# Rebalancing the last graphs' residual, statistics and normalisation among the Scalar, Pool and Vector engines at the kernel's tail

A Trainium2 kernel in raw Bass, reviewed for correctness before it was run.

## The reference

~~~python
import numpy as np
import jax
import jax.numpy as jnp
def _softmax(x, axis=-1):
    return jax.nn.softmax(x, axis=axis)
def _gelu(x):
    return jax.nn.gelu(x, approximate=True)
def _silu(x):
    return jax.nn.silu(x)
def _sigmoid(x):
    return jax.nn.sigmoid(x)
def _layernorm(x, axis=-1, eps=1e-05):
    m = jnp.mean(x, axis=axis, keepdims=True)
    v = jnp.var(x, axis=axis, keepdims=True)
    return (x - m) / jnp.sqrt(v + eps)
def _scatter_add(tgt, idx, src, axis=0):
    return tgt.at[idx].add(src)
def _segment_sum(src, seg, n):
    return jax.ops.segment_sum(src, seg, n)
kernel_name = 'mk_adj_resnorm_d2_adj_r2_f76ee5'
def setup_inputs(seed: int=0):
    np.random.seed(seed)
    _w = jnp.asarray
    def _rec_inputs():
        import jax
        import jax.numpy as jnp
        _gk = jax.random.key(seed)
        x = 7.22e-05 + 1 * jax.random.normal(jax.random.fold_in(_gk, 1), (16, 512, 128), jnp.float32)
        _w = (1.0 + jnp.arange(512, dtype=jnp.float32)) ** (-0.5)
        _w = _w / _w.mean()
        _pij = jnp.clip(0.015625 * _w[:, None] * _w[None, :], 0.0, 1.0)
        _a = jax.random.uniform(jax.random.fold_in(_gk, 2), (16, 512, 512)) < _pij
        _af = _a.astype(jnp.float32)
        adj = _af
        _nm = jnp.ones((16, 512), dtype=bool)
        nodemask = jnp.where(_nm, 1.0, 0.0).astype(jnp.float32)
        return (x, adj, nodemask)
    x, adj, nodemask = _rec_inputs()
    def _L0_gnn_setup():
        import jax, jax.numpy as jnp
        import numpy as np
        B, N, D, C, L = (64, 256, 128, 128, 5)
        EDGE_P = 0.02
        def _gru_cell(m, h, w_ih, w_hh, b_ih, b_hh):
            gi = m @ w_ih.T + b_ih
            gh = h @ w_hh.T + b_hh
            i_r, i_z, i_n = jnp.split(gi, 3, axis=-1)
            h_r, h_z, h_n = jnp.split(gh, 3, axis=-1)
            r = jax.nn.sigmoid(i_r + h_r)
            z = jax.nn.sigmoid(i_z + h_z)
            n = jnp.tanh(i_n + r * h_n)
            return (1.0 - z) * n + z * h
        key = jax.random.key(seed)
        ks = jax.random.split(key, 8)
        x = jax.random.normal(ks[0], (B, N, D), dtype=jnp.float32)
        adj = (jax.random.uniform(ks[1], (B, N, N)) < EDGE_P).astype(jnp.float32)
        mask = jnp.ones((B, N), dtype=jnp.float32)
        s = 1.0 / np.sqrt(C).astype(np.float32)
        weight = jax.random.uniform(ks[2], (L, C, C), minval=-s, maxval=s, dtype=jnp.float32)
        w_ih = jax.random.uniform(ks[3], (3 * C, C), minval=-s, maxval=s, dtype=jnp.float32)
        w_hh = jax.random.uniform(ks[4], (3 * C, C), minval=-s, maxval=s, dtype=jnp.float32)
        b_ih = jax.random.uniform(ks[5], (3 * C,), minval=-s, maxval=s, dtype=jnp.float32)
        b_hh = jax.random.uniform(ks[6], (3 * C,), minval=-s, maxval=s, dtype=jnp.float32)
        return dict(x=x, adj=adj, mask=mask, weight=weight, w_ih=w_ih, w_hh=w_hh, b_ih=b_ih, b_hh=b_hh)
    _L0_gnn_all = _L0_gnn_setup()
    _L0_gnn_in = {k: v for k, v in _L0_gnn_all.items() if k in ('weight', 'w_ih', 'w_hh', 'b_ih', 'b_hh')}
    del _L0_gnn_all
    def _L1_gnn_setup():
        import jax, jax.numpy as jnp
        import numpy as np
        GROUPS = [list(range(25)), [0, 1, 2, 3, 4, 5, 6, 7, 8], [0, 9, 10, 11, 12, 13, 14], [6, 7, 8, 12, 13, 14], [3, 4, 5, 9, 10, 11]]
        B, N, D_IN, D_HID = (4096, 25, 128, 256)
        def _graph_conv(x, adj, W, b):
            n = adj.shape[-1]
            A = adj + jnp.eye(n, dtype=adj.dtype)
            deg = jnp.sum(A, axis=-1)
            deg_safe = jnp.where(deg == 0, 1.0, deg)
            dinv = jnp.where(deg == 0, 0.0, deg_safe ** (-0.5))
            norm_adj = dinv[:, :, None] * A * dinv[:, None, :]
            support = jnp.einsum('bnd,de->bne', x, W)
            out = jnp.einsum('bnm,bme->bne', norm_adj, support) + b
            return jax.nn.relu(out)
        key = jax.random.key(seed)
        ks = jax.random.split(key, 7)
        s1 = float(np.sqrt(6.0 / (D_IN + D_HID)))
        s2 = float(np.sqrt(6.0 / (D_HID + D_IN)))
        return {'x': jax.random.normal(ks[0], (B, N, D_IN), dtype=jnp.float32), 'adj': jax.random.uniform(ks[1], (B, N, N), dtype=jnp.float32), 'W1': jax.random.uniform(ks[2], (5, D_IN, D_HID), jnp.float32, -s1, s1), 'b1': jnp.zeros((5, D_HID), dtype=jnp.float32), 'W2': jax.random.uniform(ks[3], (5, D_HID, D_IN), jnp.float32, -s2, s2), 'b2': jnp.zeros((5, D_IN), dtype=jnp.float32), 'fusion_w': jnp.ones((5,), dtype=jnp.float32)}
    _L1_gnn_all = _L1_gnn_setup()
    _L1_gnn_in = {k: v for k, v in _L1_gnn_all.items() if k in ('W1', 'b1', 'W2', 'b2', 'fusion_w')}
    del _L1_gnn_all
    return {'x': x, 'adj': adj, 'nodemask': nodemask, 'L0_gnn_weight': _L0_gnn_in['weight'], 'L0_gnn_w_ih': _L0_gnn_in['w_ih'], 'L0_gnn_w_hh': _L0_gnn_in['w_hh'], 'L0_gnn_b_ih': _L0_gnn_in['b_ih'], 'L0_gnn_b_hh': _L0_gnn_in['b_hh'], 'L1_gnn_W1': _L1_gnn_in['W1'], 'L1_gnn_b1': _L1_gnn_in['b1'], 'L1_gnn_W2': _L1_gnn_in['W2'], 'L1_gnn_b2': _L1_gnn_in['b2'], 'L1_gnn_fusion_w': _L1_gnn_in['fusion_w']}
def reference(x, adj, nodemask, L0_gnn_weight, L0_gnn_w_ih, L0_gnn_w_hh, L0_gnn_b_ih, L0_gnn_b_hh, L1_gnn_W1, L1_gnn_b1, L1_gnn_W2, L1_gnn_b2, L1_gnn_fusion_w):
    import jax
    import jax.numpy as jnp
    def _L0_gnn_ref(x, adj, mask, weight, w_ih, w_hh, b_ih, b_hh):
        import jax, jax.numpy as jnp
        import numpy as np
        B, N, D, C, L = (64, 256, 128, 128, 5)
        EDGE_P = 0.02
        def _gru_cell(m, h, w_ih, w_hh, b_ih, b_hh):
            gi = m @ w_ih.T + b_ih
            gh = h @ w_hh.T + b_hh
            i_r, i_z, i_n = jnp.split(gi, 3, axis=-1)
            h_r, h_z, h_n = jnp.split(gh, 3, axis=-1)
            r = jax.nn.sigmoid(i_r + h_r)
            z = jax.nn.sigmoid(i_z + h_z)
            n = jnp.tanh(i_n + r * h_n)
            return (1.0 - z) * n + z * h
        A = (adj != 0).astype(x.dtype)
        h = x
        for l in range(weight.shape[0]):
            m = jnp.einsum('bnd,de->bne', h, weight[l])
            agg = jnp.einsum('bij,bid->bjd', A, m)
            h = _gru_cell(agg, h, w_ih, w_hh, b_ih, b_hh)
        return h * mask[..., None]
    def _L1_gnn_ref(x, adj, W1, b1, W2, b2, fusion_w):
        import jax, jax.numpy as jnp
        import numpy as np
        GROUPS = [list(range(25)), [0, 1, 2, 3, 4, 5, 6, 7, 8], [0, 9, 10, 11, 12, 13, 14], [6, 7, 8, 12, 13, 14], [3, 4, 5, 9, 10, 11]]
        B, N, D_IN, D_HID = (4096, 25, 128, 256)
        def _graph_conv(x, adj, W, b):
            n = adj.shape[-1]
            A = adj + jnp.eye(n, dtype=adj.dtype)
            deg = jnp.sum(A, axis=-1)
            deg_safe = jnp.where(deg == 0, 1.0, deg)
            dinv = jnp.where(deg == 0, 0.0, deg_safe ** (-0.5))
            norm_adj = dinv[:, :, None] * A * dinv[:, None, :]
            support = jnp.einsum('bnd,de->bne', x, W)
            out = jnp.einsum('bnm,bme->bne', norm_adj, support) + b
            return jax.nn.relu(out)
        norm_w = jax.nn.softmax(fusion_w)
        fused = jnp.zeros_like(x)
        for g, idx_list in enumerate(GROUPS):
            idx = jnp.asarray(idx_list)
            x_g = x[:, idx, :]
            adj_g = adj[:, idx][:, :, idx]
            h = _graph_conv(x_g, adj_g, W1[g], b1[g])
            out_g = _graph_conv(h, adj_g, W2[g], b2[g])
            fused = fused.at[:, idx, :].add(norm_w[g] * out_g)
        return fused
    x = _layernorm(x + _L0_gnn_ref(x, adj, nodemask, L0_gnn_weight, L0_gnn_w_ih, L0_gnn_w_hh, L0_gnn_b_ih, L0_gnn_b_hh), axis=-1)
    x = _layernorm(x + _L1_gnn_ref(x, adj, L1_gnn_W1, L1_gnn_b1, L1_gnn_W2, L1_gnn_b2, L1_gnn_fusion_w), axis=-1)
    return x
_drawn_inputs = setup_inputs
def setup_inputs(seed=0):
    import zlib
    import numpy as np
    out = dict(_drawn_inputs(seed))
    spreads = {'L1_gnn_b1': (0.0, 0.8), 'L1_gnn_b2': (0.0, 2.0), 'L1_gnn_fusion_w': (1.0, 0.6)}
    factors = {'L1_gnn_W1': 3.957, 'L1_gnn_W2': 3.175}
    for name, (base, spread) in spreads.items():
        noise = np.random.default_rng([zlib.crc32(name.encode()), seed]).standard_normal(out[name].shape)
        drawn = base * np.exp(spread * noise) if base else spread * noise
        out[name] = jnp.asarray(drawn.astype(out[name].dtype))
    for name, factor in factors.items():
        out[name] = (out[name] * factor).astype(out[name].dtype)
    return out
~~~

## The kernel before

This version passed the check below.

Parts that the change does not touch are left out, as marked.

~~~python
from contextlib import ExitStack
from math import e as EULER
import concourse.bass as bass
from concourse import mybir
ALU = mybir.AluOpType
ACT = mybir.ActivationFunctionType
AX_X = mybir.AxisListType.X
F32 = mybir.dt.float32
F16 = mybir.dt.float16
F8 = mybir.dt.float8e4
U32 = mybir.dt.uint32
P = 128
B, N, D = 16, 512, 128
L = 5
NI = N // P
K = B * L
GROUPS = [list(range(25)), [0, 1, 2, 3, 4, 5, 6, 7, 8], [0, 9, 10, 11, 12, 13, 14],
          [6, 7, 8, 12, 13, 14], [3, 4, 5, 9, 10, 11]]
G = len(GROUPS)
HID = 256
NH = HID // P
Q = 4
S = P // Q
NC = B // Q
EPS = 1e-5
WARM_UP = 6
WSCALE = 1024.0
UNSCALE = 1.0 / WSCALE
ROUNDS = [(0, 1, 2, 3),
# ... lines 30 to 43 left out
GRAPH = [g for turn in ROUNDS for g in turn]
LAYER = [GRAPH[:t].count(g) for t, g in enumerate(GRAPH)]
STEP_OF = {(g, l): t for t, (g, l) in enumerate(zip(GRAPH, LAYER))}
FIRST = [STEP_OF[b, 0] for b in range(B)]
FINAL = [STEP_OF[b, L - 1] for b in range(B)]
PREV = [STEP_OF[g, l - 1] if l else None for g, l in zip(GRAPH, LAYER)]
BY_DMA = E0 = 12
SPLIT = [l < L - 1 or g < BY_DMA for g, l in zip(GRAPH, LAYER)]
KEPT = [sum(SPLIT[:t + 1]) for t in range(K)]
TURNED = [3 if b < BY_DMA else 1 for b in range(B)]
SCALED = [t + (3 if b < BY_DMA else 2) for b, t in enumerate(TURNED)]
NEW_LAYER = [LAYER.index(l) for l in range(L)]
assert len(GRAPH) == K and FIRST == sorted(FIRST) and FINAL == sorted(FINAL)
assert all(t - p >= 4 for t, p in enumerate(PREV) if p is not None)
SUMMED = {t: 1 if GRAPH[t] == 9 else 2 for t in FIRST[4:]}
CAST_AT = {4: 5, 5: 6, 6: 11, 7: 15, 8: 19, 9: 23, 10: 27, 11: 36, 12: 46, 13: 49, 14: 51, 15: 53}
LOAD_A_AT = {4: 3, 5: 4, 6: 8, 7: 12, 8: 16, 9: 20, 10: 24, 11: 31, 12: 39, 13: 43, 14: 47, 15: 50}
LOAD_X_AT = {4: 2, 5: 3, 6: 9, 7: 15, 8: 25, 9: 28, 10: 34, 11: 37, 12: 44, 13: 46, 14: 48, 15: 51}
# ... lines 62 to 64 left out
TAIL = NC - 1
SLOT = [Q * sum(len(m) for m in GROUPS[1:g]) for g in range(1, G + 1)]
PACK = SLOT[-1]
FULL = Q * len(GROUPS[0])
WIDE = FULL + PACK
BATCH_AT = {"prep": (62, 0), "A01": (64, 0), "A2": (71, 1), "B0": (72, 0), "B1": (72, 1), "S": (73, 0),
            "T": (73, 1), "D": (74, 0), "sum": (75, 0)}
BATCH_MM = {n: i + 1 for i, n in enumerate(("selt", "bdd", "A01", "A2", "B0a", "B0b", "B1a", "B1b", "Sa", "Sb",
                                            "Ta", "Tb", "Da", "Db", "sum"))}
BATCH_EA = {n: i + 1 for i, n in enumerate(("selt", "A01", "A2", "B0a", "B0b", "B1a", "B1b", "Sa", "Sb",
                                            "Ta", "Tb", "Db"))}
BATCH_GP = {n: i + 1 for i, n in enumerate(("zero", "sel", "ge", "le", "br", "bda", "row"))}
EARLY = K - 2
assert E0 == Q * TAIL
COLS_OF = [slice(S if t >= K - Q else 0, N) for t in range(K)]
ROWS_OF = [S if max(m) >= S // 2 else S // 2 for m in GROUPS]
BIAS_ROW = len(GROUPS[0])
assert BIAS_ROW < S
LAST_BIAS_ROW = P - S + BIAS_ROW
assert ROWS_OF == [S] + [S // 2] * (G - 1)
COL = [sum(Q * r for r in ROWS_OF[:g]) for g in range(G + 1)]
# ... lines 86 to 98 left out
def graph_net_kernel(nc, x, adj, nodemask, weight, w_ih, w_hh, b_ih, b_hh, W1, b1, W2, b2, fusion_w, out):
    ctx = ExitStack()
    with ctx:
        def sb(name, shape, dt):
            return ctx.enter_context(nc.sbuf_tensor(name, shape, dt))
        def pb(name, shape):
            return ctx.enter_context(nc.psum_tensor(name, shape, F32))
        def sem(name):
            return ctx.enter_context(nc.semaphore(name))
        A8 = sb("A8", [P, B, NI, N], F8)
        HT = sb("HT", [P, B, 2, N], F16)
        H = sb("H", [P, B, N], F32)
        AS = sb("AS", [P, 3, NI, N], F32)
        XS = sb("XS", [P, 3, NI, D], F32)
        XR = sb("XR", [P, 3, NI, D], F32)
        NAT = sb("NAT", [P, 2, 2, NI, D], F16)
        AG = sb("AG", [P, 2, 2, N], F16)
        Y = sb("Y", [P, 4, NI, D], F32)
        YM = sb("YM", [P, NI, D], F32)
        R = sb("R", [P, N], F32)
        Z = sb("Z", [P, N], F32)
        T = sb("T", [P, N], F32)
        ZH = sb("ZH", [P, N], F32)
        WC = sb("WC", [P, L, 2, 3, D], F16)
        WH = sb("WH", [P, 2, 3, D], F16)
        BRZ = sb("BRZ", [P, 2], F32)
        BHN = sb("BHN", [P, 1], F32)
        IDF = sb("IDF", [P, P], F32)
        I32 = sb("I32", [P, S], F32)
        rows_m, rows_i, rows_h, rows_1 = 0, B * NI, B * NI + 3, B * NI + 6
        ROWS = sb("ROWS", [rows_1 + G * NH, P], F32)
        COLS = sb("COLS", [P, rows_1 + G * NH], F32)
        MASK = COLS[:, 0:rows_i].rearrange("p (b i) -> p b i", b=B)
        BI = COLS[:, rows_i:rows_h]
        BH = COLS[:, rows_h:rows_1]
        B1 = COLS[:, rows_1:].rearrange("p (g j) -> p g j", g=G)
        ST = sb("ST", [P, NI, 6], F32)
        ZST = sb("ZST", [P, 6], F32)
        ZSTB = sb("ZSTB", [P, TAIL, 6], F32)
        MV = sb("MV", [P, 4 + NC, NI, 2], F32)
        VE = sb("VE", [P, 4 + NC, NI + 1], F32)
        RS = sb("RS", [P, 4 + NC, NI + 1], F32)
        NB = sb("NB", [P, 4, NI + 1], F32)
        NHALF = sb("NHALF", [P, G * NC], F32)
        ONE = sb("ONE", [P, 2], F32)
        BD = sb("BD", [P, G, NC, Q, S], F32)
        X1 = sb("X1", [P, NC, D], F32)
        CM = sb("CM", [P, G, S], F32)
        CMT = sb("CMT", [P, G, S], F32)
        FW = sb("FW", [P, G], F32)
        FX = sb("FX", [P, G], F32)
        EC = sb("EC", [P, G], F32)
        FS = sb("FS", [P, 4], F32)
        MS = sb("MS", [P, G], F32)
        DEG = sb("DEG", [P, 3, G * NC], F32)
        DG = [DEG[:, i, :] for i in range(3)]
        W1S = sb("W1S", [P, G, HID], F32)
        W2S = sb("W2S", [P, G, NH, D], F32)
        BDT = sb("BDT", [P, G, Q, S], F32)
        YT = sb("YT", [P, COL[G]], F32)
        H1 = sb("H1", [P, NH, G, P], F32)
        S2 = sb("S2", [P, G, D], F32)
        ZO = sb("ZO", [P, D], F32)
        scr = BD[:, :, :, :, :].rearrange("p g c q s -> p (g c q s)")
        WI = scr[:, 0:3 * D].rearrange("p (g e) -> p g e", g=3)
        WHS = scr[:, 3 * D:6 * D].rearrange("p (g e) -> p g e", g=3)
        WL = scr[:, 6 * D:11 * D].rearrange("p (l e) -> p l e", l=L)
        WT = scr[:, 11 * D:15 * D]
        WIT = WT[:, 0:3 * D]
        WLT = scr[:, 14 * D:19 * D].rearrange("p (l e) -> p l e", l=L)
        y_flat = Y[:, :, :, :].rearrange("p s i d -> p (s i d)")
        y_end = G * NC * S
        AM = y_flat[:, 0:y_end].rearrange("p (g c m) -> p g c m", g=G, c=NC)
        AT = y_flat[:, y_end:2 * y_end].rearrange("p (g c m) -> p g c m", g=G, c=NC)
        AB = y_flat[:, 2 * y_end:2 * y_end + NC * S].rearrange("p (c m) -> p c m", c=NC)
        AMF = y_flat[:, 0:y_end].rearrange("p (x m) -> p x m", m=S)
# ... lines 175 to 185 left out
        XE = as_flat[:, 0:D]
        RE = as_flat[:, D:2 * D]
        ZE = as_flat[:, 2 * D:3 * D]
        TE = as_flat[:, 3 * D:4 * D]
        ZHE = as_flat[:, 4 * D:5 * D]
        HE = as_flat[:, 5 * D:6 * D]
        YE = pA2[:, 0, 0:P]
        AGE = as_flat[:, 7 * D:8 * D].bitcast(F16).rearrange("p (h q n) -> p h q n", h=2, q=Q)
        HP = as_flat[:, 8 * D:9 * D].rearrange("p (q n) -> p q n", q=Q)
        ME = ONE[:, 1:2]
        def as_part(at, n):
            return as_flat[:, 9 * D + at:9 * D + at + n]
        YTB = as_part(0, TAIL * WIDE).rearrange("p (c x) -> p c x", c=TAIL)
        H1B = as_part(720, NH * TAIL * WIDE).rearrange("p (h c x) -> p h c x", h=NH, c=TAIL)
        STB = as_part(2160, TAIL * 2 * P).rearrange("p (c x) -> p c x", c=TAIL)
        S2B = as_part(2928, TAIL * 2 * D).rearrange("p (c j e) -> p c j e", c=TAIL, j=2)
        FUB = as_part(3696, TAIL * D).rearrange("p (c e) -> p c e", c=TAIL)
        BDD = as_part(4080, TAIL * P).rearrange("p (c x) -> p c x", c=TAIL)
        SELT = as_part(4464, P)
        BDA = as_part(2928, TAIL * WIDE).rearrange("p (c x) -> p c x", c=TAIL)
        SEL = as_part(720, P)
        GM = as_part(848, PACK)
        BR = as_part(976, PACK)
        RDB = as_part(0, TAIL * D)
# ... lines 210 to 213 left out
        LAST_BANKS = [pA2[:, 1, :], pC, pA2[:, 0, :], pC, pA2[:, 1, :], pR, pZ]
        LAST_PARTS = [slice(0, 3), slice(3, G)]
        FUT = pF[:, 0:D]
        BACK_BANKS = [pF] * (B - 1) + [pHN]
        AGC = pC[:, 0:S]
# ... lines 219 to 255 left out
        BD_STEPS = 4 + Q
# ... lines 257 to 274 left out
        t_v = sem("t_v")
        u_v = sem("u_v")
        n_a = sem("n_a")
        e_v = sem("e_v")
        h_v = sem("h_v")
        h_hi = sem("h_hi")
        h_lo = sem("h_lo")
        back_t = [sem(f"back_t{i}") for i in range(2)]
        f_sum = sem("f_sum")
        f_mm = sem("f_mm")
        f_ym = sem("f_ym")
        f_y = sem("f_y")
        f_st = sem("f_st")
        f_mv = sem("f_mv")
        f_var = sem("f_var")
        f_rs = sem("f_rs")
        z_p = sem("z_p")
        f_nb = sem("f_nb")
        f_sc = sem("f_sc")
        f_x1 = sem("f_x1")
        f_on = sem("f_on")
        f_dn = sem("f_dn")
        f_dv = sem("f_dv")
        c_mm = sem("c_mm")
        c_ea = sem("c_ea")
# ... lines 300 to 329 left out
        def _(sp):
# ... lines 331 to 337 left out
            def transpose(t):
# ... lines 339 to 344 left out
                else:
                    sp.wait_ge(ag_mm, t - 1)
                    if LAYER[t - 2] == 0 and t >= 4:
                        sp.wait_ge(turn[t % 2], 16 * ((t - 2) // 2))
                    sp.wait_ge(h_lo, KEPT[PREV[t]])
                    sp.dma_start_transpose(NAT[:, t % 2, :, :, :].rearrange("p h i d -> p (h i) d"),
                                           HT[:, b, :, :].rearrange("p h n -> p (h n)"))\
                        .then_inc(turn[t % 2], 16)
            def turn_back(b):
                sp.wait_ge(h_lo, KEPT[FINAL[b]])
                if b < 4:
                    sp.wait_ge(bd_p, BD_STEPS - 1)
                else:
                    sp.wait_ge(st_y[b % 4], 32 * (b // 4))
                sp.dma_start_transpose(y_halves(b).rearrange("p h i d -> p (h i) d"),
                                       HT[:, b, :, :].rearrange("p h n -> p (h n)")).then_inc(back_t[b % 2], 16)
            def store_y(b):
                if E0 <= b < B - 2:
                    sp.wait_ge(f_dn, b - E0 + 1)
                if b >= B - 2:
                    sp.wait_ge(f_dv, b - B + 3)
                if b == B - 1:
                    sp.dma_start(out[b, S:P, :], Y[S:P, b % 4, 0, :]).then_inc(st_y[b % 4], 16)
                sp.wait_ge(f_on, b + 1)
                if b < B - 1:
                    sp.dma_start(out[b, S:P, :], Y[S:P, b % 4, 0, :]).then_inc(st_y[b % 4], 16)
                sp.dma_start(out[b, P:N, :].rearrange("(i p) d -> p i d", p=P),
                             Y[:, b % 4, 1:NI, :]).then_inc(st_y[b % 4], 16)
            def store_z(c):
                sp.wait_ge(g_zo, 1)
                sp.dma_start(out[Q * c:Q * c + Q, 0:S, :], FUB[:, c, :]).then_inc(st_z, 16)
# ... lines 376 to 406 left out
            for slot in range(4):
                sp.wait_ge(st_y[slot], 32 * (B // 4))
            sp.wait_ge(st_z, 16 * NC)
        @block.gpsimd
        def _(pool):
# ... lines 412 to 430 left out
            def first_state(t):
# ... lines 432 to 435 left out
                else:
                    pool.wait_ge(turn[t % 2], 16 * (t // 2))
                g_.tensor_tensor(H[:, b, :], HT[:, b, 0, :], HT[:, b, 1, :], ALU.add).then_inc(hm, 1)
            def kept_share(k):
                b = GRAPH[k]
# ... lines 441 to 447 left out
            def halves(b):
                if b > 0:
                    pool.wait_ge(f_y, b)
                pool.wait_ge(back_t[b % 2], 16 * (b // 2 + 1))
                g_.tensor_tensor(YM[:, :, :], y_halves(b)[:, 0], y_halves(b)[:, 1], ALU.add).then_inc(f_sum, 1)
            def state_lo(k):
                b = GRAPH[k]
                pool.wait_ge(h_hi, KEPT[k])
                g_.tensor_tensor(HT[:, b, 1, :], H[:, b, :], HT[:, b, 0, :], ALU.subtract).then_inc(h_lo, 1)
            def residual(b):
                pool.wait_ge(f_ym, b + 1)
                if b >= 4:
                    pool.wait_ge(st_y[b % 4], 32 * (b // 4))
                pool.wait_ge(ld_xr[b % 3], 16 * (b // 3 + 1))
                g_.tensor_tensor(Y[:, b % 4, :, :], YM[:, :, :], XR[:, b % 3, :, :], ALU.add).then_inc(f_y, 1)
            def inverse_root(b):
                w = b % 4
                if b >= 4:
                    pool.wait_ge(f_on, b - 3)
                if b < E0:
                    pool.wait_ge(f_mv, b + 1)
                    g_.tensor_scalar(VE[:, w, 0:NI], MV[:, w, :, 1], 1.0 + EPS, EPS * EPS, ALU.mult, ALU.add)
                    g_.tensor_scalar(VE[:, w, NI:NI + 1], MV[:, w, 0:1, 1], EPS, None, ALU.add).then_inc(f_sc, 1)
                    pool.wait_ge(f_sc, 3 * b + 1)
                    g_.tensor_tensor(RS[:, w, :], VE[:, w, :], NHALF[:, 0:NI + 1], ALU.pow).then_inc(f_sc, 1)
# ... lines 473 to 483 left out
            def prepare_batch(k):
# ... lines 485 to 505 left out
                elif 59 <= k < 61:
# ... lines 507 to 512 left out
                    if g == G - 1:
                        last.then_inc(g_gp, 1)
                        pool.wait_ge(g_gp, BATCH_GP["bda"])
                        rows = BD[:, 0, 0:TAIL, :, 0:len(GROUPS[0])].rearrange("p c q n -> p (c q) n")
                        g_.tensor_scalar(rows, rows, IDF[:, BIAS_ROW:BIAS_ROW + 1], None, ALU.add).then_inc(g_gp, 1)
                elif k == 57:
                    for g in range(1, G):
# ... lines 520 to 545 left out
            def early_root():
                pool.wait_ge(e_var, 3)
                g_.tensor_tensor(RS[:, 4 + TAIL, 1:2], VE[:, 4 + TAIL, 1:2], NHALF[:, 0:1], ALU.pow).then_inc(e_rs, 1)
            def normalise(b, blocks):
                w = b % 4
                for i in blocks:
                    last = g_.tensor_scalar(Y[:, w, i, :], Y[:, w, i, :], MV[:, w, i, 0:1], RS[:, w, i:i + 1],
                                            ALU.subtract, ALU.mult)
                last.then_inc(f_dn, 1)
            links = [0]
            def link(ins):
# ... lines 557 to 612 left out
            for k in range(2, K):
# ... lines 614 to 638 left out
                        first_state(t)
                for b in range(B):
                    if k == FINAL[b] + TURNED[b] and b < B - 2:
                        residual(b)
                    if k == FINAL[b] + SCALED[b] - 1 and b < E0:
                        inverse_root(b)
                prepare(k)
                prepare_batch(k)
            assert links[0] == BD_STEPS - 1
            residual(B - 2)
            pool.wait_ge(f_nb, E0 + 2)
            normalise(E0, range(2))
            inverse_root(B - 2)
            normalise(E0 + 1, range(2))
            inverse_root(B - 1)
            pool.wait_ge(z_v, 3)
            g_.tensor_tensor(RS[:, 4 + TAIL, 0:1], VE[:, 4 + TAIL, 0:1], NHALF[:, 0:1], ALU.pow).then_inc(z_p, 1)
        @block.tensor
        def _(pe):
            mm = nc.tensor.matmul
            tr = nc.tensor.transpose
            pe.wait_ge(ident, 2)
            for _ in range(WARM_UP):
                mm(pHN[:, 0:P], IDF[:, :], IDF[:, :], start=True, stop=True)
            def transpose_x(t, bank):
                pe.wait_ge(ld_x[t], 16)
# ... lines 665 to 763 left out
            def early_back():
                pe.wait_ge(e_h, 2)
                tr(pA2[:, 0, 0:P], HE, IDF[:, :]).then_inc(e_tr, 1)
            def back(b):
                pe.wait_ge(h_v, FINAL[b] + 1)
                if b == BY_DMA:
# ... lines 770 to 774 left out
                elif b > BY_DMA:
                    pe.wait_ge(f_ym, b)
                for i in range(NI):
                    last = tr(BACK_BANKS[b][:, i * P:(i + 1) * P], H[:, b, i * P:(i + 1) * P], IDF[:, :])
                last.then_inc(f_mm, 1)
            def conv_a(c, bank):
                pe.wait_ge(ag_lo, K)
# ... lines 782 to 815 left out
            def batch(stage):
# ... lines 817 to 833 left out
                elif stage in ("B0", "B1"):
# ... lines 835 to 837 left out
                    if h == 0:
                        pe.wait_ge(f_ym, E0)
                    else:
                        pe.wait_ge(g_ea, BATCH_EA["B0b"])
# ... lines 842 to 923 left out
            for k in range(1, K):
# ... lines 925 to 941 left out
                if k == EARLY - 1:
                    early_aggregate()
                    back(E0)
                if k == EARLY:
                    early_back()
                    back(E0 + 1)
                gates_of_messages(k)
                if k <= 2:
                    aggregate(k + 1)
            back(B - 2)
            conv_b(1, LAST_BANKS[2])
            pe.wait_ge(c_ea, 2)
            conv_s(range(0, 3), LAST_BANKS[3])
            back(B - 1)
            pe.wait_ge(c_ea, 3)
            conv_s(range(3, G), LAST_BANKS[4])
            pe.wait_ge(f_ym, B - 1)
            mm(FUT, IDF[:, :], X1[:, TAIL, :], start=True, stop=False)
            pe.wait_ge(ld_m, 16 * Q)
            pe.wait_ge(sig_r, K)
            pe.wait_ge(c_ea, 4)
            conv_d(range(0, 3), LAST_BANKS[5])
            pe.wait_ge(sig_z, K)
            pe.wait_ge(c_ea, 5)
            conv_d(range(3, G), LAST_BANKS[6])
            pe.wait_ge(c_ea, 6)
            conv_sum(range(0, 3), FUT)
            pe.wait_ge(c_ea, 7)
            conv_sum(range(3, G), FUT)
        @block.scalar
        def _(act):
# ... lines 973 to 978 left out
            def load_weights(k):
# ... lines 980 to 993 left out
                if k == 59:
                    act.wait_ge(bd_p, BD_STEPS - 1)
                    fn(BDT[:, :, :, :].rearrange("p g q s -> p g (q s)"),
                       BD[:, :, TAIL, :, :].rearrange("p g q s -> p g (q s)"), ACT.Copy).then_inc(b2_v, 1)
                if k == EARLY - 12:
                    act.wait_ge(a_cast, 2 * (B - 1))
# ... lines 1000 to 1006 left out
            def load_xr(b):
                if b >= 3:
                    act.wait_ge(f_y, b - 2)
                act.dma_start(XR[:, b % 3, :, :], x[b, :, :].rearrange("(i p) d -> p i d", p=P)).then_inc(ld_xr[b % 3], 16)
            def natural_hi(t):
                b = GRAPH[t]
# ... lines 1013 to 1015 left out
                if t >= 4 and LAYER[t - 2] == 0:
                    act.wait_ge(turn[t % 2], 16 * ((t - 2) // 2))
                fn(NAT[:, t % 2, 0, :, :], XS[:, b % 3, :, :], ACT.Copy).then_inc(nat_hi, 1)
            def transposed_hi(t, bank):
                act.wait_ge(x_t, t + 1)
                fn(HT[:, t, 0, :], bank[:, :], ACT.Copy).then_inc(x_hi, 1)
            def merged_hi(l, bank):
                act.wait_ge(wc_mm, l + 1)
                fn(WC[:, l, 0, :, :].rearrange("p g d -> p (g d)"), bank[:, 0:3 * D], ACT.Copy,
                   scale=WSCALE).then_inc(wc_hi, 1)
            def aggregated_hi(k):
                act.wait_ge(ag_mm, k + 1)
                if k >= 2:
                    act.wait_ge(in_mm, k - 1)
                fn(AG[:, k % 2, 0, :], pA2[:, k % 2, :], ACT.Copy).then_inc(ag_hi, 1)
            def state_hi(k):
                act.wait_ge(h_v, k + 1)
                fn(HT[:, GRAPH[k], 0, :], H[:, GRAPH[k], :], ACT.Copy).then_inc(h_hi, 1)
            def reset_gate(k):
                act.wait_ge(r_mm, k + 1)
                if k > 0:
                    act.wait_ge(t_v, k)
                cs = COLS_OF[k]
                fn(R[:, cs], pR[:, cs], ACT.Sigmoid, bias=BRZ[:, 0:1], scale=UNSCALE).then_inc(sig_r, 1)
            def update_gate(k):
                act.wait_ge(z_mm, k + 1)
# ... lines 1042 to 1044 left out
                cs = COLS_OF[k]
                fn(Z[:, cs], pZ[:, cs], ACT.Sigmoid, bias=BRZ[:, 1:2], scale=UNSCALE).then_inc(sig_z, 1)
            def new_gate(k):
                act.wait_ge(u_v, k + 1)
                cs = COLS_OF[k]
                fn(pIN[:, cs], T[:, cs], ACT.Tanh, bias=BI[:, 2:3], scale=UNSCALE).then_inc(n_a, 1)
            def masked(b):
                act.wait_ge(f_mm, b - BY_DMA + 1)
                act.wait_ge(f_y, b)
                for i in range(NI):
                    last = fn(YM[:, i, :], BACK_BANKS[b][:, i * P:(i + 1) * P], ACT.Copy, scale=MASK[:, b, i:i + 1])
                last.then_inc(f_ym, 1)
            def early_hi():
                act.wait_ge(e_ac, 1)
                fn(AGE[:, 0, Q - 1, :], AGC, ACT.Copy).then_inc(e_hi, 1)
            def early_gate(out, bank, bias, done):
                act.wait_ge(e_mm, 1)
                fn(out, bank, ACT.Sigmoid, bias=bias, scale=UNSCALE).then_inc(done, 1)
            def early_new():
                act.wait_ge(e_t, 2)
                fn(pINE, TE, ACT.Tanh, bias=BI[:, 2:3], scale=UNSCALE).then_inc(e_n, 1)
            def normalise(b, blocks=range(NI)):
                w = b % 4
                act.wait_ge(f_nb, b + 1)
                if b < E0:
                    n = b % Q
                    fn(X1[S * n:S * n + S, b // Q, :], Y[0:S, w, 0, :], ACT.Identity,
                       bias=NB[0:S, w, NI:NI + 1], scale=RS[0:S, w, NI:NI + 1]).then_inc(f_x1, 1)
                    blocks = list(blocks)[1:] + [0]
                for i in blocks:
                    if b < E0 and i == 0:
                        act.wait_ge(f_x1, b + 1)
                    last = fn(Y[:, w, i, :], Y[:, w, i, :], ACT.Identity,
                              bias=NB[:, w, i:i + 1], scale=RS[:, w, i:i + 1])
                last.then_inc(f_on, 1)
            def read_a(c, bank):
                act.wait_ge(c_mm, 1)
                fn(YT[:, :], bank[:, 0:COL[G]], ACT.Copy).then_inc(c_ea, 1)
            def read_b(part, bank):
                act.wait_ge(c_mm, 2 + part)
                act.wait_ge(zero_p, 1)
                groups = LAST_PARTS[part]
                n = COL[groups.stop] - COL[groups.start]
                for g in range(groups.start, groups.stop):
                    for h in range(NH):
                        at = h * n + COL[g] - COL[groups.start]
                        last = fn(H1[:, h, g, :].rearrange("p (q n) -> p q n", n=S)[:, :, 0:ROWS_OF[g]],
# ... lines 1092 to 1097 left out
            def batch(stage):
                if stage == "prep":
                    act.wait_ge(g_mm, BATCH_MM["selt"])
                    fn(SELT, pC[:, 0:P], ACT.Copy).then_inc(g_ea, 1)
                elif stage == "A01":
                    act.wait_ge(g_mm, BATCH_MM["A01"])
                    fn(YTB[:, 0:2, :].rearrange("p c x -> p (c x)"), pC[:, 0:2 * WIDE], ACT.Copy).then_inc(g_ea, 1)
                elif stage == "A2":
                    act.wait_ge(g_mm, BATCH_MM["A2"])
                    fn(YTB[:, 2, :], pC[:, 0:WIDE], ACT.Copy).then_inc(g_ea, 1)
                elif stage in ("B0", "B1"):
                    h = int(stage[1])
# ... lines 1110 to 1116 left out
                elif stage == "S":
# ... lines 1118 to 1120 left out
                    fn(STB[:, :, 0:P].rearrange("p c (q n) -> p c q n", q=Q)[:, :, :, 0:n],
                       full.rearrange("p c (q n) -> p c q n", q=Q), ACT.Copy).then_inc(g_ea, 1)
                    act.wait_ge(g_mm, BATCH_MM["Sb"])
                    fn(STB[:, :, P:P + PACK], short, ACT.Copy).then_inc(g_ea, 1)
                elif stage == "T":
                    for j, name in enumerate(("Ta", "Tb")):
                        act.wait_ge(g_mm, BATCH_MM[name])
                        fn(S2B[:, :, j, :], wide[j], ACT.Copy).then_inc(g_ea, 1)
                elif stage == "D":
                    act.wait_ge(g_mm, BATCH_MM["Db"])
# ... lines 1131 to 1141 left out
            fn(WH[:, 0, :, :].rearrange("p g d -> p (g d)"), pA2[:, 1, 0:3 * D], ACT.Copy,
               scale=WSCALE).then_inc(wh_hi, 1)
            transposed_hi(0, pF)
            act.wait_ge(wi_t, 1)
            fn(WT, pIN[:, :], ACT.Copy).then_inc(wi_v, 1)
            merged_hi(0, pIN)
            natural_hi(1)
# ... lines 1149 to 1202 left out
            read_b(1, LAST_BANKS[2])
            def read_s(part):
                act.wait_ge(c_mm, 4 + part)
                groups = LAST_PARTS[part]
                n = (groups.stop - groups.start) * D
                fn(S2[0:LAST_BIAS_ROW, groups, :].rearrange("p g e -> p (g e)"),
                   LAST_BANKS[3 + part][0:LAST_BIAS_ROW, 0:n], ACT.Copy).then_inc(c_ea, 1)
            def read_d(part):
                act.wait_ge(c_mm, 6 + part)
                groups = LAST_PARTS[part]
                n = (groups.stop - groups.start) * D
                fn(H1[:, 0, groups, :].rearrange("p g e -> p (g e)"), LAST_BANKS[5 + part][:, 0:n],
                   ACT.Relu).then_inc(c_ea, 1)
            act.wait_ge(b2_v, 1)
            read_s(0)
            normalise(E0 + 1, range(2, NI))
            read_s(1)
            read_d(0)
            read_d(1)
            normalise(B - 2, range(2))
            normalise(B - 1, range(2, NI))
            act.wait_ge(z_o, 1)
            act.dma_start(out[E0:B, 0:S, :], ZO[:, :]).then_inc(st_z, 16)
        @block.vector
        def _(dve):
            v = nc.vector
            links = [0]
            def link(ins):
                links[0] += 1
                ins.then_inc(chain, 1)
                dve.wait_ge(chain, links[0])
            def transposed_lo(t, bank):
                dve.wait_ge(x_hi, t + 1)
                v.tensor_tensor(HT[:, t, 1, :], bank[:, :], HT[:, t, 0, :], ALU.subtract).then_inc(x_lo, 1)
            def split_lo(dst_hi, dst_lo, bank):
                return v.scalar_tensor_tensor(out=dst_lo, in0=bank[:, 0:3 * D].rearrange("p (g d) -> p g d", g=3),
                                              scalar=WSCALE, in1=dst_hi, op0=ALU.mult, op1=ALU.subtract)
            def merged_lo(l, bank):
# ... lines 1241 to 1255 left out
            def candidate(k):
                cs = COLS_OF[k]
                dve.wait_ge(sig_r, k + 1)
                v.scalar_tensor_tensor(out=T[:, cs], in0=pHN[:, cs], scalar=BHN[:, 0:1], in1=R[:, cs],
                                       op0=ALU.add, op1=ALU.mult).then_inc(t_v, 1)
                dve.wait_ge(t_v, k + 1)
                dve.wait_ge(in_mm, k + 1)
                v.tensor_tensor(T[:, cs], pIN[:, cs], T[:, cs], ALU.add).then_inc(u_v, 1)
            def new_state(k):
                cs = COLS_OF[k]
# ... lines 1266 to 1274 left out
            def early_candidate():
                dve.wait_ge(e_r, 1)
                dve.wait_ge(e_mm, 2)
                v.scalar_tensor_tensor(out=TE, in0=pHNE, scalar=BHN[:, 0:1], in1=RE,
                                       op0=ALU.add, op1=ALU.mult).then_inc(e_t, 1)
                dve.wait_ge(e_t, 1)
                v.tensor_tensor(TE, pINE, TE, ALU.add).then_inc(e_t, 1)
            def early_state():
                dve.wait_ge(e_n, 1)
# ... lines 1284 to 1288 left out
            def early_stats():
                dve.wait_ge(e_tr, 1)
                dve.wait_ge(ld_e, 16)
                v.scalar_tensor_tensor(out=YE, in0=pA2[:, 0, 0:P], scalar=ME, in1=XE,
                                       op0=ALU.mult, op1=ALU.add).then_inc(e_y, 1)
                dve.wait_ge(e_y, 1)
                v.bn_stats(ZST[:, :], YE).then_inc(e_var, 1)
                dve.wait_ge(e_var, 1)
                v.bn_aggr(MV[:, 4 + TAIL, 1, :], ZST[:, :]).then_inc(e_var, 1)
                dve.wait_ge(e_var, 2)
                v.tensor_scalar(VE[:, 4 + TAIL, 1:2], MV[:, 4 + TAIL, 1:2, 1], EPS, None, ALU.add).then_inc(e_var, 1)
            def early_x():
                dve.wait_ge(e_rs, 1)
                v.tensor_scalar(X1[:, TAIL, :], YE, MV[:, 4 + TAIL, 1, 0:1], RS[:, 4 + TAIL, 1:2],
                                ALU.subtract, ALU.mult).then_inc(e_x, 1)
            def masked(b):
                if b < BY_DMA:
                    dve.wait_ge(f_sum, b + 1)
                    src = YM[:, :, :]
                else:
                    dve.wait_ge(f_mm, b - BY_DMA + 1)
                    dve.wait_ge(f_y, b)
                    src = BACK_BANKS[b][:, :].rearrange("p (i d) -> p i d", i=NI)
                v.tensor_tensor(YM[:, :, :], src, MASK[:, b, :].unsqueeze(2).to_broadcast([P, NI, D]), ALU.mult).then_inc(f_ym, 1)
            def stats_of_rows(b):
                dve.wait_ge(f_y, b + 1)
                for i in range(NI):
                    last = v.bn_stats(ST[:, i, :], Y[:, b % 4, i, :])
                last.then_inc(f_st, 1)
            def variances(b):
                w = b % 4
                dve.wait_ge(f_st, b + 1)
                if b >= 4:
                    dve.wait_ge(f_nb, b - 3)
                for i in range(NI):
                    last = v.bn_aggr(MV[:, w, i, :], ST[:, i, :])
                last.then_inc(f_mv, 1)
                if b >= E0:
                    dve.wait_ge(f_mv, b + 1)
                    v.tensor_scalar(VE[:, w, 0:NI], MV[:, w, :, 1], 1.0 + EPS, EPS * EPS, ALU.mult, ALU.add)\
                        .then_inc(f_var, 1)
            def stats(b):
# ... lines 1331 to 1336 left out
            def scales(b):
                w = b % 4
                root_of(b)
                v.scalar_tensor_tensor(out=NB[:, w, 0:NI], in0=MV[:, w, :, 0], scalar=-1.0, in1=RS[:, w, 0:NI],
                                       op0=ALU.mult, op1=ALU.mult).then_inc(f_nb, 1)
            def normalise(b, blocks):
                w = b % 4
                root_of(b)
                for i in blocks:
                    last = v.tensor_scalar(Y[:, w, i, :], Y[:, w, i, :], MV[:, w, i, 0:1], RS[:, w, i:i + 1],
                                           ALU.subtract, ALU.mult)
                last.then_inc(f_dv, 1)
            def masked_residual(b):
                dve.wait_ge(f_mm, b - BY_DMA + 1)
                dve.wait_ge(st_y[b % 4], 32 * (b // 4))
                dve.wait_ge(ld_xr[b % 3], 16 * (b // 3 + 1))
                for i in range(NI):
                    last = v.scalar_tensor_tensor(out=Y[:, b % 4, i, :], in0=BACK_BANKS[b][:, i * P:(i + 1) * P],
                                                  scalar=MASK[:, b, i:i + 1], in1=XR[:, b % 3, i, :],
                                                  op0=ALU.mult, op1=ALU.add)
                last.then_inc(f_y, 1)
            def softmax_shift():
                dve.wait_ge(ld_f, 16)
                link(v.tensor_reduce(FS[:, 1:2], FW[:, :], AX_X, ALU.max))
                v.tensor_scalar(FX[:, :], FW[:, :], FS[:, 1:2], None, ALU.subtract).then_inc(fw_x, 1)
            def softmax_scale():
                dve.wait_ge(fw_p, 1)
                link(v.tensor_reduce(FS[:, 2:3], FW[:, :], AX_X, ALU.add))
                link(v.reciprocal(FS[:, 0:1], FS[:, 2:3]))
                link(v.tensor_scalar(FW[:, :], FW[:, :], FS[:, 0:1], None, ALU.mult))
            def sum_degrees():
                dve.wait_ge(am_p, 1)
                link(v.tensor_reduce(DG[0], AMF, AX_X, ALU.add))
                link(v.tensor_scalar(DG[2], DG[0], 0.0, None, ALU.is_equal))
                v.tensor_tensor(DG[0], DG[0], DG[2], ALU.add)
# ... lines 1372 to 1411 left out
            def batch_matrices():
# ... lines 1413 to 1418 left out
                link(v.tensor_tensor(STB[:, :, P + PACK:P + PACK + G - 1],
                                     pC[:, None, P + 1:P + G].to_broadcast([P, TAIL, G - 1]),
                                     FW[:, None, 1:G].to_broadcast([P, TAIL, G - 1]), ALU.mult))
                v.tensor_tensor(blocks, blocks, BR[:, None, :].to_broadcast([P, TAIL, PACK]), ALU.add).then_inc(g_dv, 1)
            def batch_first():
                dve.wait_ge(g_mm, BATCH_MM["Da"])
                v.scalar_tensor_tensor(out=FUB[:, :, :], in0=wide[0], scalar=0.0, in1=X1[:, 0:TAIL, :],
                                       op0=ALU.max, op1=ALU.add).then_inc(g_fu, 1)
            def batch_sum():
                dve.wait_ge(g_mm, BATCH_MM["sum"])
                dve.wait_ge(g_fu, 1)
                v.tensor_tensor(FUB[:, :, :], wide[1], FUB[:, :, :], ALU.add).then_inc(g_fu, 1)
                dve.wait_ge(g_fu, 2)
                for c in range(TAIL):
# ... lines 1433 to 1438 left out
                dve.wait_ge(g_z, 2)
                v.tensor_scalar(VE[:, 4:4 + TAIL, 0], MV[:, 4:4 + TAIL, 0, 1], EPS, None, ALU.add).then_inc(g_z, 1)
            def batch_normalise():
                dve.wait_ge(g_rs, 1)
# ... lines 1443 to 1446 left out
            def stats_z():
# ... lines 1448 to 1451 left out
                dve.wait_ge(z_v, 2)
                v.tensor_scalar(VE[:, 4 + TAIL, 0:1], MV[:, 4 + TAIL, 0:1, 1], EPS, None, ALU.add).then_inc(z_v, 1)
            def normalise_z():
                dve.wait_ge(z_p, 1)
# ... lines 1456 to 1475 left out
            for k in range(1, K):
# ... lines 1477 to 1529 left out
                if k == EARLY - 1:
                    early_candidate()
                if k == EARLY:
                    variances(E0)
                prepare(k)
            masked(B - 2)
            scales(E0 + 1)
            new_state(K - 1)
            stats(B - 2)
            masked_residual(B - 1)
            dve.wait_ge(f_mv, B - 1)
            stats_of_rows(B - 1)
            scales(B - 2)
            variances(B - 1)
            normalise(B - 2, range(2, NI))
            stats_z()
            scales(B - 1)
            normalise(B - 1, range(2))
            normalise_z()
_INS = ['x', 'adj', 'nodemask', 'L0_gnn_weight', 'L0_gnn_w_ih', 'L0_gnn_w_hh', 'L0_gnn_b_ih', 'L0_gnn_b_hh',
        'L1_gnn_W1', 'L1_gnn_b1', 'L1_gnn_W2', 'L1_gnn_b2', 'L1_gnn_fusion_w']
def kernel(**inputs):
    import numpy as _np
    import concourse.bacc as _bacc
    from concourse.bass_utils import run_bass_kernel_spmd as _run
    nc = _bacc.Bacc("TRN2", target_bir_lowering=False, num_devices=1)
    arrays, args = {}, []
    for name in _INS:
        a = _np.ascontiguousarray(inputs[name])
        arrays[f"in_{name}_dram"] = a
        args.append(nc.dram_tensor(f"in_{name}_dram", a.shape, mybir.dt.from_np(a.dtype), kind="ExternalInput").ap())
    args.append(nc.dram_tensor("out_dram", (B, N, D), F32, kind="ExternalOutput").ap())
# ... lines 1562 to 1565 left out
~~~

## The change

The change shortens the tail after the last GRU step. The Vector engine keeps blocks 0 and 1 of the last graph's masked residual. Blocks 2 and 3 are masked by the Scalar engine into `YM` and added to `XR` by Pool, which signals a new semaphore `f_yh`. Pool's half of graph 13's normalisation moves to the Scalar engine, `back(B - 1)` moves behind the second `conv_s`, and `variances(B - 1)` runs before `scales(B - 2)`.

~~~diff
--- before.py
+++ after.py
@@ -283,8 +283,9 @@
         f_sum = sem("f_sum")
         f_mm = sem("f_mm")
         f_ym = sem("f_ym")
         f_y = sem("f_y")
+        f_yh = sem("f_yh")
         f_st = sem("f_st")
         f_mv = sem("f_mv")
         f_var = sem("f_var")
         f_rs = sem("f_rs")
@@ -358,10 +359,10 @@
                     sp.wait_ge(st_y[b % 4], 32 * (b // 4))
                 sp.dma_start_transpose(y_halves(b).rearrange("p h i d -> p (h i) d"),
                                        HT[:, b, :, :].rearrange("p h n -> p (h n)")).then_inc(back_t[b % 2], 16)
             def store_y(b):
-                if E0 <= b < B - 2:
-                    sp.wait_ge(f_dn, b - E0 + 1)
+                if b == E0:
+                    sp.wait_ge(f_dn, 1)
                 if b >= B - 2:
                     sp.wait_ge(f_dv, b - B + 3)
                 if b == B - 1:
                     sp.dma_start(out[b, S:P, :], Y[S:P, b % 4, 0, :]).then_inc(st_y[b % 4], 16)
@@ -647,10 +648,14 @@
             assert links[0] == BD_STEPS - 1
             residual(B - 2)
             pool.wait_ge(f_nb, E0 + 2)
             normalise(E0, range(2))
+            pool.wait_ge(f_ym, B)
+            pool.wait_ge(st_y[(B - 1) % 4], 32 * ((B - 1) // 4))
+            pool.wait_ge(ld_xr[(B - 1) % 3], 16 * ((B - 1) // 3 + 1))
+            g_.tensor_tensor(Y[:, (B - 1) % 4, 2:NI, :], YM[:, 2:NI, :], XR[:, (B - 1) % 3, 2:NI, :],
+                             ALU.add).then_inc(f_yh, 1)
             inverse_root(B - 2)
-            normalise(E0 + 1, range(2))
             inverse_root(B - 1)
             pool.wait_ge(z_v, 3)
             g_.tensor_tensor(RS[:, 4 + TAIL, 0:1], VE[:, 4 + TAIL, 0:1], NHALF[:, 0:1], ALU.pow).then_inc(z_p, 1)
         @block.tensor
@@ -951,11 +956,11 @@
             back(B - 2)
             conv_b(1, LAST_BANKS[2])
             pe.wait_ge(c_ea, 2)
             conv_s(range(0, 3), LAST_BANKS[3])
-            back(B - 1)
             pe.wait_ge(c_ea, 3)
             conv_s(range(3, G), LAST_BANKS[4])
+            back(B - 1)
             pe.wait_ge(f_ym, B - 1)
             mm(FUT, IDF[:, :], X1[:, TAIL, :], start=True, stop=False)
             pe.wait_ge(ld_m, 16 * Q)
             pe.wait_ge(sig_r, K)
@@ -1075,8 +1080,10 @@
                     if b < E0 and i == 0:
                         act.wait_ge(f_x1, b + 1)
                     last = fn(Y[:, w, i, :], Y[:, w, i, :], ACT.Identity,
                               bias=NB[:, w, i:i + 1], scale=RS[:, w, i:i + 1])
+                if b == E0 + 1 and blocks[0] > 0:
+                    return
                 last.then_inc(f_on, 1)
             def read_a(c, bank):
                 act.wait_ge(c_mm, 1)
                 fn(YT[:, :], bank[:, 0:COL[G]], ACT.Copy).then_inc(c_ea, 1)
@@ -1213,13 +1220,21 @@
                 n = (groups.stop - groups.start) * D
                 fn(H1[:, 0, groups, :].rearrange("p g e -> p (g e)"), LAST_BANKS[5 + part][:, 0:n],
                    ACT.Relu).then_inc(c_ea, 1)
             act.wait_ge(b2_v, 1)
+            def masked_half(b):
+                act.wait_ge(f_mm, b - BY_DMA + 1)
+                act.wait_ge(f_y, b)
+                for i in range(2, NI):
+                    last = fn(YM[:, i, :], BACK_BANKS[b][:, i * P:(i + 1) * P], ACT.Copy, scale=MASK[:, b, i:i + 1])
+                last.then_inc(f_ym, 1)
             read_s(0)
+            read_s(1)
+            masked_half(B - 1)
             normalise(E0 + 1, range(2, NI))
-            read_s(1)
             read_d(0)
             read_d(1)
+            normalise(E0 + 1, range(2))
             normalise(B - 2, range(2))
             normalise(B - 1, range(2, NI))
             act.wait_ge(z_o, 1)
             act.dma_start(out[E0:B, 0:S, :], ZO[:, :]).then_inc(st_z, 16)
@@ -1312,8 +1327,10 @@
                 v.tensor_tensor(YM[:, :, :], src, MASK[:, b, :].unsqueeze(2).to_broadcast([P, NI, D]), ALU.mult).then_inc(f_ym, 1)
             def stats_of_rows(b):
                 dve.wait_ge(f_y, b + 1)
                 for i in range(NI):
+                    if b == B - 1 and i == 2:
+                        dve.wait_ge(f_yh, 1)
                     last = v.bn_stats(ST[:, i, :], Y[:, b % 4, i, :])
                 last.then_inc(f_st, 1)
             def variances(b):
                 w = b % 4
@@ -1349,9 +1366,9 @@
             def masked_residual(b):
                 dve.wait_ge(f_mm, b - BY_DMA + 1)
                 dve.wait_ge(st_y[b % 4], 32 * (b // 4))
                 dve.wait_ge(ld_xr[b % 3], 16 * (b // 3 + 1))
-                for i in range(NI):
+                for i in range(2):
                     last = v.scalar_tensor_tensor(out=Y[:, b % 4, i, :], in0=BACK_BANKS[b][:, i * P:(i + 1) * P],
                                                   scalar=MASK[:, b, i:i + 1], in1=XR[:, b % 3, i, :],
                                                   op0=ALU.mult, op1=ALU.add)
                 last.then_inc(f_y, 1)
@@ -1538,10 +1555,10 @@
             stats(B - 2)
             masked_residual(B - 1)
             dve.wait_ge(f_mv, B - 1)
             stats_of_rows(B - 1)
+            variances(B - 1)
             scales(B - 2)
-            variances(B - 1)
             normalise(B - 2, range(2, NI))
             stats_z()
             scales(B - 1)
             normalise(B - 1, range(2))
~~~

## The check

The check is the build for the chip, then a run in the instruction-level simulator with its race detector on. The run must end, and the outputs must be finite and agree with the reference within bounds. The ways it can end:

A. it passes
B. a data race: two accesses to the same memory (SBUF, PSUM or DRAM) that nothing orders, a PSUM bank conflict among them
C. a semaphore race: a wait that different increments can meet, or an increment or clear that is not ordered with a wait and can change what the wait sees
D. deadlock or hang: instructions wait on each other for ever, whether the build finds the cycle, the simulator stops, or the run times out
E. NaN or inf turns up in an output or on the way
F. wrong values: finite, but they differ from the reference by more than the check allows
G. a read of memory that was never written or still holds another tile's data, or an access out of bounds
H. the build refuses the kernel: no space, an operand or instruction that the hardware rules do not allow, or a check of the builder such as low-precision accumulation
I. the chip stops the program with an error

## The review, before the run

With B = 16, E0 = BY_DMA = 12 and NI = 4, the affected graphs are 13, 14 and 15.

**`f_ym`.** Graphs 0 to 14 bring it to 15, and `masked_half(15)` makes it 16. That function waits `f_y >= 15`, which needs Pool's `residual(14)`, which itself waited `f_ym >= 15`. The sixteenth increment therefore cannot overtake the fifteenth. Pool's `pool.wait_ge(f_ym, B)` and PE's wait for 15 are both sound.

**`f_y`.** Pool supplies 15. The Vector engine's sixteenth comes after `stats(14)`, which waits for 15. No wait can be met by the wrong increment.

**`YM`.** The Scalar engine overwrites blocks 2 and 3 only after `f_y >= 15`, when `residual(14)` has finished reading. Pool reads them after `f_ym >= 16`. Safe.

**`Y` slot 3 and `XR` slot 0.** Pool waits `st_y[3] >= 96` (graphs 3, 7 and 11 at 32 each) and `ld_xr[0] >= 96` (six loads). Vector writes blocks 0:2 and Pool writes 2:4, so they are disjoint. `bn_stats` waits `f_y >= 16` and, at i == 2, `f_yh >= 1`. Safe.

**`ST`, `MV`, `VE`.** `dve.wait_ge(f_mv, B - 1)` protects `ST`. `variances(15)` touches slot 3, last used by graph 11, and needs `f_nb >= 12`. Moving it before `scales(14)` only makes `f_var` arrive earlier, in the same order from one engine.

**`f_on`, `f_dn`.** The first call for graph 13 returns without an increment, and `normalise(E0 + 1, range(2))` gives the fourteenth. The total stays 16. `store_y(13)` needs only `f_on >= 14`, and in-order Scalar execution covers blocks 2 and 3. `f_dn` now reaches 1, and the visible wait asks for 1.

**Deadlock.** PE runs `conv_s(3..G)` (needs `c_ea` 3 from `read_b(1)`) and then `back(15)`. Scalar runs `read_s(0)`, `read_s(1)` and then `masked_half`, so `c_mm` 4 and 5 come first. Pool blocks on `f_ym` 16 before `inverse_root(14)`, but nothing leading to 16 needs that root. Vector reaches `scales(14)` only after `f_yh`, which Pool signals before `inverse_root(14)`. No cycle found.

**PE banks.** `back(15)` writes `pHN` after `h_v >= K`, past the last `candidate` read. `FUT` in `pF` still waits `f_ym >= 15`. Safe.

**Numerics.** The arithmetic is the same fp32 mask multiply and add, so rounding is not a concern.

**Least trusted: `BACK_BANKS[15]`, which is `pHN`.** Four 128-column fp32 blocks fill one 2 KiB bank. Before the change only Vector read it after `back(15)`. Now two engines do:
- Vector: `in0=BACK_BANKS[b][:, i * P:(i + 1) * P]` for columns 0 to 255.
- Scalar: the same bank in `masked_half`, for columns 256 to 511.

Both are released by the same `f_mm >= 4`. Scalar adds `f_y >= 15`, and Vector has also passed `f_y >= 15` through `stats(14)`. Neither waits for the other: Vector does not wait `f_ym` 16, and Scalar does not wait `f_y` 16.

The columns are disjoint, but all 128 partitions and the bank are shared. The Trainium skill's "PSUM — Partial Sum Buffer" says ScalarE and VectorE may not access one bank and quadrant at the same time, two reads included, and that such reads return wrong data. No line closes this. The other visible Scalar/Vector pairs on one bank are chained, as with `x_hi` before `transposed_lo`.

The doubt is whether the detector counts two reads of disjoint columns as a bank conflict. If it looks only for a write, the version passes. Timing could also separate the two, because Vector first runs `stats(14)`.

Chances: A 0.42, B 0.48, C 0.02, D 0.03, E 0.01, F 0.02, G 0.01, H 0.01, I 0.00

Forecast: B

## The result

The version failed with a data race.

~~~text
PsumBankConflict: PSUM bank conflict (core 0): DVE READ(pHN) and the earlier Activation READ(pHN) both use PSUM bank 3, partitions 0-31, and nothing orders them: the earlier instruction is Activation instruction #586 and engine DVE is only synchronized with Activation instructions through #582. Two engines may not access one 2048-byte PSUM bank within the same 32-partition quadrant at the same time, reads included and whether or not their bytes overlap (here partitions 0-127 on Activation and 0-127 on DVE): the bank is one single-ported RAM per partition and the hardware does not arbitrate. On trn2 the NEFF runs to completion and NRT reports TRAINIUM_NC_ERROR_TYPE_PSUM_COLLISION (NRT_EXEC_COMPLETED_WITH_ERR, code 1004), a colliding read can return corrupted data and a colliding Activation or DVE write is mostly dropped; measured for every pairing of a PE write, an Activation read or write and a DVE read or write in one block, clean across quadrants and across banks. Order the two with a semaphore wait, or put them on different banks. (neuron-cc's scheduler fences such pairs, in a pass concourse does not run; Tile serializes the accesses to each PSUM bank.)
Prior Instruction I-5580 : ACT Activation out=[dt.float32@YM_set+384:[[512, 128], [1, 128]]] in=[dt.float32@pHN_set+384:[[512, 128], [1, 128]], 0, dt.float32@COLS_set+63:[[80, 128], [1, 1]], 0] func=ActivationFunctionType.Copy  update:S[f_ym]++1
Current Instruction I-6946 : DVE TensorScalarPtr wait:S[ld_xr0]>=96 out=[dt.float32@Y_set+1536:[[2048, 128], [1, 128]]] in=[dt.float32@pHN_set:[[512, 128], [1, 128]], dt.float32@COLS_set+60:[[80, 128], [1, 1]], dt.float32@XR_set:[[1536, 128], [1, 128]]] op0=AluOpType.mult reverse0=False op1=AluOpType.add reverse1=False apply_transpose=False is_tensor_scalar_addr=False is_scalar_tensor_tensor=True is_tensor_tensor_scan=False negate_second_output=False 
Prior Instruction Traceback:
  File 
~~~

## The repair

A later version passed the same check. Against the failing version:

~~~diff
--- before.py
+++ after.py
@@ -774,19 +774,20 @@
                 if b == BY_DMA:
                     pe.wait_ge(g_dv, 1)
                 if b == E0:
                     pe.wait_ge(g_fu, 2)
                 if b == B - 1:
                     pe.wait_ge(t_v, K)
                 elif b > BY_DMA:
                     pe.wait_ge(f_ym, b)
                 for i in range(NI):
-                    last = tr(BACK_BANKS[b][:, i * P:(i + 1) * P], H[:, b, i * P:(i + 1) * P], IDF[:, :])
+                    bank = pIN if b == B - 1 and i >= 2 else BACK_BANKS[b]
+                    last = tr(bank[:, i * P:(i + 1) * P], H[:, b, i * P:(i + 1) * P], IDF[:, :])
                 last.then_inc(f_mm, 1)
             def conv_a(c, bank):
                 pe.wait_ge(ag_lo, K)
                 pe.wait_ge(e_x, 1)
                 mm(bank[:, 0:COL[1]], X1[:, c, :], BD[:, 0, c, :, :], start=True, stop=True)
                 mm(bank[:, COL[1]:COL[G]].rearrange("p (g q n) -> p g q n", g=G - 1, q=Q), X1[:, c, :],
                    BD[:, 1:G, c, :, 0:S // 2], start=True, stop=True).then_inc(c_mm, 1)
             def conv_b(part, bank):
                 groups = LAST_PARTS[part]
@@ -1219,19 +1220,19 @@
                 groups = LAST_PARTS[part]
                 n = (groups.stop - groups.start) * D
                 fn(H1[:, 0, groups, :].rearrange("p g e -> p (g e)"), LAST_BANKS[5 + part][:, 0:n],
                    ACT.Relu).then_inc(c_ea, 1)
             act.wait_ge(b2_v, 1)
             def masked_half(b):
                 act.wait_ge(f_mm, b - BY_DMA + 1)
                 act.wait_ge(f_y, b)
                 for i in range(2, NI):
-                    last = fn(YM[:, i, :], BACK_BANKS[b][:, i * P:(i + 1) * P], ACT.Copy, scale=MASK[:, b, i:i + 1])
+                    last = fn(YM[:, i, :], pIN[:, i * P:(i + 1) * P], ACT.Copy, scale=MASK[:, b, i:i + 1])
                 last.then_inc(f_ym, 1)
             read_s(0)
             read_s(1)
             masked_half(B - 1)
             normalise(E0 + 1, range(2, NI))
             read_d(0)
             read_d(1)
             normalise(E0 + 1, range(2))
             normalise(B - 2, range(2))
~~~

## Which parts matter

Each of these was run through the same check:

- only the part of the repair at lines 783 to 783 (from `last = tr(BACK_BANKS[b][:, i * P:(i + 1) * P], H[:, b, i * P:(i + 1) *`) of the failing version: failed with a data race, as before
- only the part of the repair at lines 1228 to 1228 (from `last = fn(YM[:, i, :], BACK_BANKS[b][:, i * P:(i + 1) * P], ACT.Copy, `) of the failing version: gave wrong values ("output 0 (16, 512, 128): relative error 4.434e-02 (under 2e-2 is asked for); farthest at (15, 497, 34): 0.245216503739357 for -0.9201450347900391")

## Why

**The fault.** For graph 15, `BACK_BANKS[15]` is `pHN`, and `back(B - 1)` writes all four transposed blocks there. Four blocks of 128 fp32 columns are 2048 bytes, exactly one bank. Before the change only the Vector engine read that bank after the transposes. The change splits the reading:

- Vector, in `masked_residual`, now runs `for i in range(2):` and reads `BACK_BANKS[b]` for blocks 0 and 1.
- Scalar, in the new `masked_half`, runs `for i in range(2, NI):` and reads `BACK_BANKS[b]` for blocks 2 and 3.

Both wait `f_mm` at `b - BY_DMA + 1` = 4, which PE raises once after the last transpose. That orders each reader after the writer and leaves the readers unordered with each other. Vector's other waits are on `st_y[3]` and `ld_xr[0]`. Scalar's other wait is `f_y` at 15, which Vector's sixteenth increment does not serve. Scalar's last read raises `f_ym` to 16, but only Pool waits for that value.

**The message.** The operands identify both instructions.

- The Activation reads `pHN_set+384` with `COLS_set+63` and updates `f_ym`. 384 is block 3, and 63 = 15 * 4 + 3 is the mask column of graph 15, block 3. This is the last trip of `masked_half(15)`.
- The Vector instruction reads `pHN_set` from column 0 with `COLS_set+60`, and writes `Y_set+1536` = 3 * 512, which is slot 3, block 0. This is the first trip of `masked_residual(15)`.

Vector is "only synchronized with Activation instructions through #582", while this read is #586. The columns are disjoint, but the rule covers the whole bank within a 32-partition quadrant, reads included. The message rests on the missing order and does not say that the two overlapped in time.

**The repair.** `back` now sends blocks 2 and 3 of graph 15 to `pIN`, and `masked_half` reads them there. Vector is then the only reader of `pHN` after these transposes and Scalar reads another bank, so the two may still run in parallel. This removes the shared bank, so it is a cure and does not merely silence the check.

The part runs show that both edits are needed:

- With only the `back` edit, Scalar still reads `pHN`, and the race stays.
- With only the `masked_half` edit, the run gets as far as comparing values and gives wrong ones, because the transposed blocks never reach `pIN`. The farthest error is at graph 15, row 497, which is in block 3, one of Scalar's two.

Reusing `pIN` is plausible by the code. `back(B - 1)` waits `h_v` at `FINAL[15] + 1`, which is K, and so comes after the last state update. The body of `new_state` is partly left out, so the order against its reads rests on the passing run.

The moved `back(B - 1)`, the moved `variances(B - 1)`, `f_yh`, and the changes to `f_on` and `f_dn` all stay in the version that passed, so none of them is the fault.

**Not settled.** Making `masked_half` wait `f_y` at 16 would also order the two reads, at the price of the overlap. This was not run. The evidence does not say what `pIN` held in the wrong-value run. Something left by the last GRU step is likely, since `new_gate` writes there.

## On a chip

Yes, if the two reads meet in time. The Trainium skill's "PSUM — Partial Sum Buffer" page reports that a ScalarE read overlapping a VectorE read in one bank and quadrant raised `PSUM_COLLISION` on every execute measured, at disjoint columns too, and that colliding reads mostly return wrong data. Whether these two short streams would overlap on silicon is not shown.

## The review in hindsight

The review forecast B and named the right bank, the right two reads and the missing order. The deciding step was to compare the `f_mm` and `f_y` waits on both sides and then note "Neither waits for the other: Vector does not wait `f_ym` 16, and Scalar does not wait `f_y` 16."

Its one real flaw is the hedge that gave A 0.42. It supposed "If it looks only for a write, the version passes" just after stating that the rule covers two reads, and the check's own list counts a PSUM bank conflict as a data race. It added "Timing could also separate the two, because Vector first runs `stats(14)`". A lucky schedule is no order: the tool's objection is that "nothing orders them", so timing should have carried little weight.

The other passages on semaphores, buffers and deadlock agree with the outcome. The repaired version changes only the bank of graph 15's blocks 2 and 3 and passes.

## What to carry to other kernels

When work on one PSUM tile is split between two engines, look at the bank and not at the columns. Two readers released by the same producer semaphore are ordered by it after the producer but not against each other, and reads of one bank and quadrant by two engines that nothing orders are a conflict. Give each engine its own bank, changing the producer and the reader together and checking that earlier uses of the new bank are ordered before the producer's write, or make one engine wait until the other's reads are complete, checking that the wait closes no cycle. Moving only the reader leaves it with whatever the new bank held before.
